# A change to a kernel

A Trainium2 kernel in raw Bass. Each change is traced through the code before it is run; then its result is given, and at the end why.

## The kernel

This version passes the check below. Parts that the changes do not touch are left out, as marked.

~~~python
from contextlib import ExitStack
from math import exp, factorial, log
import concourse.bass as bass
from concourse import mybir
ALU = mybir.AluOpType
ACT = mybir.ActivationFunctionType
AX = mybir.AxisListType
F32 = mybir.dt.float32
F16 = mybir.dt.float16
BF16 = mybir.dt.bfloat16
P = 128
EPS = 1e-5
MASKED = 1e30
LOG_OFFSET = 0.8916015625
LOG_SHIFT = -31.3262757157778
LOG_GAIN = exp(LOG_SHIFT)
ROOT_SHIFT = 5.930873622256664
ROOT_GAIN = -0.0019921336708390485
SQUARE_FLOOR = (log(1.0 + 1e-6 + LOG_OFFSET) + ROOT_SHIFT) ** 2
SINH = [1.0 / factorial(2 * k + 1) for k in range(8)]
def build(nc, a, out):
    x_d = a["L0_attn_x"]
    B, T, C = x_d.shape
    H = a["L0_attn_log_k"].shape[0]
    D = C // H
    E, _, F = a["L0_ffn_W1"].shape
    NT = T // P
    N = B * NT
    CH = C // P
    FC = F // P
    HPC = H // CH
    G = 4
    NG = H // G
    R3 = 3 * D
    QKW = 2 * C
    VAI = C + H + 1
    WCOL = QKW + VAI
    W = [P * (i + 1) for i in range(NT)]
    OFF = {3: 0, 2: 512, 0: 896, 1: 1024}
    SW = sum(W)
    REGIONS = [[3], [2, 0], [1]]
# ... lines 42 to 44 left out
    ROWS = 2 * P
    SLOTS = N + E - 1
    x2_d = nc.dram_tensor("x2_scratch", [B, P, NT, C], F32, kind="Internal").ap()
    BLOCKS = 2 * SLOTS
    SCALE = 128.0
    PER_E = CH * F
    PIECE = F
    WPIECES = 2 * E * PER_E // PIECE
    wp_d = nc.dram_tensor("weight_planes", [4, P, E * PER_E], F16, kind="Internal").ap()
    xm_d = nc.dram_tensor("rows_scratch", [N, P, C], F32, kind="Internal").ap()
    yr_d = nc.dram_tensor("results_scratch", [2 * N + BLOCKS, P, C], F32, kind="Internal").ap()
    with ExitStack() as top:
        def sem(name):
            return top.enter_context(nc.semaphore(name))
        def sb(ctx, name, shape, dt=F32):
            return ctx.enter_context(nc.sbuf_tensor(name, shape, dt))
        X = sb(top, "X", [P, N, C])
# ... lines 62 to 64 left out
        mis = top.enter_context(nc.psum_tensor("misc", [P, 512], F32))
        setup_pool = sem("setup_pool")
        passed = sem("passed")
        with ExitStack() as ctx:
            SUB = 4
            GROUPS = B * NG
            HEADS = B * H
            PERIOD = SUB * H
            STGS = 4
            LOADS = 16 * 2 * 6
            NPT = 5
            NXL = 2
            NYZ = 6
            SHIFT = 64.0
            POS = {0: (0, 0), 1: (512, 0), 3: (896, 384), 2: (1024, 0)}
            WT = sb(ctx, "WT", [P, CH, WCOL])
            WOT = sb(ctx, "WOT", [P, CH, C])
# ... lines 82 to 89 left out
            XI = sb(ctx, "XI", [P, NT, C])
            XR = sb(ctx, "XRa", [P, NT, C])
            xT = sb(ctx, "xT", [P, CH, T])
            QK = sb(ctx, "QK", [P, NT, QKW])
            SQ = sb(ctx, "SQ", [P, NT, 2 * H, D])
            HY = SQ
            QE = XI
            AI = sb(ctx, "AI", [P, 2, NT, H + 1])
# ... lines 98 to 103 left out
            QF = sb(ctx, "QFa", [P, 2, T])
            HI = sb(ctx, "HI", [P, 2, T], F16)
            LO = sb(ctx, "LO", [P, 2, T], F16)
            SST = sb(ctx, "SST", [P, STGS, 2, 2, T], F16)
            SMV = sb(ctx, "SMV", [P, STGS, 2, T], F16)
            VS = sb(ctx, "VSa", [P, 2, NT, H, 32])
            XL = sb(ctx, "XL", [P, NXL, SW])
            YZ = sb(ctx, "YZ", [P, NYZ, SW])
            PT = sb(ctx, "PTa", [P, NPT, SW])
            DG = sb(ctx, "DG", [P, 2, NT, P], F16)
            mn = sb(ctx, "mn", [P, 2, NT])
            yT = sb(ctx, "yTa", [P, T])
            Y = sb(ctx, "Y", [P, 2, NT, C])
            YT = xT
# ... lines 118 to 122 left out
            mP = [ctx.enter_context(nc.psum_tensor(f"mP{i}", [P, 512], F32)) for i in range(2)]
            SeP = [ctx.enter_context(nc.psum_tensor(f"SeP{i}", [P, 512], F32)) for i in range(2)]
            tP = [ctx.enter_context(nc.psum_tensor(f"tPa{i}", [P, 512], F32)) for i in range(2)]
            avP = ctx.enter_context(nc.psum_tensor("avP", [P, 512], F32))
            planes_d = nc.dram_tensor("planes_a_scratch", [2, 2, 4 * CH, P, T], F16, kind="Internal").ap()
            WL = PT[:, :, :].rearrange("p g w -> p (g w)")
            WQR = WL[:, 0:6 * C].rearrange("p (r c) -> p r c", r=6)
            WOR = WL[:, 6 * C:8 * C].rearrange("p (r c) -> p r c", r=2)
            WAR = WL[:, 8 * C:9 * C]
# ... lines 132 to 143 left out
                def _(sp):
                    sp.dma_start(WQR, a["L0_attn_Wqkv"].rearrange("(r p) c -> p r c", p=P)).then_inc(a_w_loaded, 16)
                    sp.dma_start(WOR, a["L0_attn_Wout"].rearrange("(r p) c -> p r c", p=P)).then_inc(a_w_loaded, 16)
                    sp.dma_start(WAR[0:H, :], a["L0_attn_Walpha"]).then_inc(a_w_loaded, 16)
                    sp.dma_start(WAR[H:H + 1, :], a["L0_attn_Wimp"]).then_inc(a_w_loaded, 16)
                    sp.dma_start(XI[:, :, :], x_t[0]).then_inc(x_loaded, 16)
# ... lines 150 to 207 left out
                    def chain(ins):
                        step[0] += 1
                        ins.then_inc(dve_a0, 1)
                        dve.wait_ge(dve_a0, step[0])
# ... lines 212 to 270 left out
            PIECES = [("x", 0, -72), ("x", 1, -69), ("q", 0, -66), ("q", 1, -63), ("q", 2, -60), ("q", 3, -57), ("a", 0, -54),
# ... lines 272 to 274 left out
            UNIT = {"e": 0, "k": CH, "h": 2 * CH}
            BEGIN = -84
            END = PERIOD * (B - 1) + 160
            def at_batch(n, offset):
                d = n - offset
                return d // PERIOD if d % PERIOD == 0 and 0 <= d // PERIOD < B else None
            def at_group(n, offset):
                d = n - offset
                return d // (SUB * G) if d % (SUB * G) == 0 and 0 <= d // (SUB * G) < GROUPS else None
            def at_pair(n, offset):
                d = n - offset
                return d // (2 * SUB) if d % (2 * SUB) == 0 and 0 <= d // (2 * SUB) < HEADS // 2 else None
            def at_norm(n, early, late):
                b = at_batch(n, late)
                if b is not None and b + 3 < B:
                    return b
                b = at_batch(n, early)
                return b if b is not None and b + 3 >= B else None
# ... lines 293 to 302 left out
            def pieces(n, delay, kinds):
                return [(kind, i, at_batch(n - delay, offset)) for kind, i, offset in PIECES
                        if kind in kinds and at_batch(n - delay, offset) is not None]
            with nc.Block() as block:
# ... lines 307 to 460 left out
                    def op(h, o, lo, hi):
                        if o % 2 == 0:
                            return SST[:, (h // 2) % STGS, o // 2, h % 2, lo:hi]
                        return SMV[:, (h // 2) % STGS, o // 2, lo:hi]
                    def value_rows(i, b, r):
                        for k in range(CH):
                            mm = pe.matmul(mis[:, r * C:(r + 1) * C], xT[:, k, (2 * i + r) * P:(2 * i + r + 1) * P],
                                           WT[:, k, QKW:QKW + C], start=(k == 0), stop=(k == CH - 1))
                        return mm
                    def output_rows(i, b, r):
                        for k in range(CH):
                            mm = pe.matmul(mis[:, r * C:(r + 1) * C], YT[:, k, (2 * i + r) * P:(2 * i + r + 1) * P],
                                           WOT[:, k, :], start=(k == 0), stop=(k == CH - 1))
                        return mm
# ... lines 475 to 585 left out
                def _(dve):
                    step = [0]
                    def chain(ins):
                        step[0] += 1
                        ins.then_inc(dve_a, 1)
                        dve.wait_ge(dve_a, step[0])
                    SS, A, MK, G1, R2, Q = (st[:, k, :] for k in (0, 2, 3, 4, 5, 6))
                    al = st[:, 8, 0:NT * (H + 1)].rearrange("p (i h) -> p i h", i=NT)
                    def by_tile(w):
                        return w.rearrange("p (i h) -> p i h", i=NT)
                    for n in range(BEGIN, END):
# ... lines 597 to 686 left out
                        for kind, i, b in pieces(n, 3, "w"):
                            dve.wait_ge(pb_out, nth[kind, i, b] + 1)
                            if i == 0 and b >= 1:
                                dve.wait_ge(rn_ready, b)
# ... lines 691 to 765 left out
        LG = sb(top, "LG", [P, N, E])
        gcol = sb(top, "gcol", [P, 4, CH])
        with ExitStack() as ctx:
            NP = H // 2
            TP = 2 * NT
            PAIRS = B * NP
            GROUPS = B * NG
            TILES = PAIRS * TP
            LAG = 4 * TP
            DEPTH = 64 + R3
            AUG = DEPTH + 2
            RING = 3
            HALF = NP // 2
            HALVES = 2 * B
            LOADS = 16 * 12
            SHIFT = 256.0
            RT = NT // 2
            WQ = sb(ctx, "WQ", [P, CH, 3 * C])
            WO = sb(ctx, "WO", [P, CH, C])
            WG = sb(ctx, "WG", [P, CH, E])
            XN = sb(ctx, "XN", [P, NT, C])
            hT = sb(ctx, "hT", [P, 2, CH, T])
            QF = sb(ctx, "QF", [P, 2 * CH, T])
            HI = sb(ctx, "HIb", [P, 2 * CH, T], F16)
            LO = sb(ctx, "LOb", [P, 2 * CH, T], F16)
            STQ = sb(ctx, "STQ", [P, RING, 2, HALF, T], F16)
            STK = sb(ctx, "STK", [P, RING, HALF, T], F16)
            VS = sb(ctx, "VS", [P, 2, NT * H * (D + 1) + 16])
            VV = VS[:, :, 0:NT * H * (D + 1)].rearrange("p s (r d) -> p s r d", d=D + 1)
            PT = sb(ctx, "PT", [P, 4, 2, NT, T])
            NM = sb(ctx, "NM", [P, 2, 2 * TP])
            NMR = sb(ctx, "NMR", [2 * TP, 2, 2, P], F16)
            nmf = sb(ctx, "nmf", [2 * TP, P])
            yT = sb(ctx, "yT", [P, T])
            Y = sb(ctx, "Yb", [P, 2, NT, C])
            rin = sb(ctx, "rinb", [P, NT, G])
            YT = sb(ctx, "YTb", [P, CH, T])
            X2 = sb(ctx, "X2", [P, NT, C])
            RS = sb(ctx, "RS", [P, NT, C])
            WST = X[:, 0:4, :].rearrange("p n c -> p (n c)")
            WHI = X[:, 4:6, :].rearrange("p n c -> p (n c)").bitcast(F16)
            WLO = X[:, 6:8, :].rearrange("p n c -> p (n c)").bitcast(F16)
# ... lines 808 to 811 left out
            shift_d = nc.dram_tensor("shift_scratch", [2, 2, 2 * TP, P], F16, kind="Internal").ap()
            planes_d = nc.dram_tensor("planes_scratch", [2, 2, 2 * CH, P, T], F16, kind="Internal").ap()
            sP = [ctx.enter_context(nc.psum_tensor(f"sP{i}", [P, 512], F32)) for i in range(2)]
            tP = [ctx.enter_context(nc.psum_tensor(f"tP{i}", [P, 512], F32)) for i in range(3)]
            avP = ctx.enter_context(nc.psum_tensor("avPb", [P, 512], F32))
            bank = [mis, ctx.enter_context(nc.psum_tensor("bankb", [P, 512], F32))]
            b_loaded = sem("b_loaded")
            b_set = sem("b_set")
            stg_set = sem("stg_set")
# ... lines 821 to 829 left out
            bank_full = sem("bank_full")
            bank_out = sem("bank_out")
            bhi = sem("bhi")
            blo = sem("blo")
            pl_stored = sem("pl_stored")
            staged = [sem(f"staged{i}") for i in range(RING)]
            s_full = sem("s_full")
            max_done = sem("max_done")
# ... lines 838 to 855 left out
            dve_b = sem("dve_b")
            def slot(step, t):
                return TP * step + t
            BEGIN = slot(-15, 0)
            END = slot(NP * (B - 1) + 26, 0)
            def at_batch(n, step, t):
                d = n - slot(step, t)
                b = d // (NP * TP)
                return b if d % (NP * TP) == 0 and 0 <= b < B else None
            def at_group(n, step, t):
                d = n - slot(step, t)
                g = d // (2 * TP)
                return g if d % (2 * TP) == 0 and 0 <= g < GROUPS else None
            def at_half(n, step, t):
                d = n - slot(step, t)
                k = d // (HALF * TP)
                return k if d % (HALF * TP) == 0 and 0 <= k < HALVES else None
            def at_piece(n, t):
                d = n - slot(NP + 25, t)
                return d // 9 if d % 9 == 0 and 0 <= d // 9 < WPIECES else None
            def piece_of(k):
                c, half = k // 2, k % 2
                e, at = c % E, (c % E) * PER_E + half * PIECE
                if c < E:
                    return a["L0_ffn_W1"][e].rearrange("(k p) f -> p k f", p=P)[:, half:half + 1, :], 0, at
                rows = FC // 2
                return a["L0_ffn_W2"][e].rearrange("(k p) c -> p k c", p=P)[:, rows * half:rows * (half + 1), :], 2, at
            USES = [("h", 0, -11, 0), ("h", 1, -11, 4), ("q", 0, -8, 1), ("q", 1, -8, 5), ("q", 2, -7, 1), ("q", 3, -7, 5),
                    ("v", 0, -2, 0), ("v", 1, -2, 4), ("y", 0, 18, 2), ("y", 1, 18, 6), ("w", 0, 19, 4), ("w", 1, 20, 0),
                    ("m", 0, 23, 0), ("m", 1, 23, 4), ("l", 0, 24, 7)]
            nth = {}
            for n in range(BEGIN, END):
                for kind, i, step, t in USES:
                    b = at_batch(n, step, t)
# ... lines 890 to 892 left out
            with nc.Block() as block:
                @block.sync
                def _(sp):
# ... lines 896 to 898 left out
                    for n, name in enumerate(["ln1_g", "ln1_b", "ln2_g", "ln2_b"]):
                        sp.dma_start(gcol[:, n, :], a["L0_ffn_" + name].rearrange("(k p) -> p k", p=P),
                                     allow_slow_non_contiguous=True).then_inc(b_loaded, 16)
                    sp.dma_start(WO[:, :, :], a["L0_ffn_Wo"].rearrange("(k p) c -> p k c", p=P)).then_inc(b_loaded, 16)
                    sp.dma_start(WG[:, :, :], a["L0_ffn_Wg"].rearrange("(k p) c -> p k c", p=P)).then_inc(b_loaded, 16)
                    for n in range(BEGIN, END):
                        k = at_piece(n, 0)
                        if k is not None:
                            if k == 0:
                                sp.wait_ge(stored_m, 32)
                                sp.wait_ge(bank_full, nth["m", 1, 1] + 1)
                            else:
                                sp.wait_ge(w_low, k)
# ... lines 912 to 920 left out
                        if g is not None:
# ... lines 922 to 927 left out
                            for par in range(2):
                                sp.dma_start(STQ[DEPTH:AUG, g // 2 % RING, par, p0:p0 + 2, :],
                                             shift_d[g % 2, :, TP * par:TP * par + TP, :].rearrange("r (q i) t -> r q (i t)", q=2)).then_inc(shifted[g % 2], 16)
                        b = at_batch(n, -6, 0)
                        if b is not None:
                            if b >= 2:
                                for k in (2 * b - 4, 2 * b - 3):
                                    sp.wait_ge(staged[k % RING], LOADS * (k // RING + 1))
                            sp.wait_ge(blo, 4 * b + 4)
                            sp.dma_start(planes_d[b % 2, 0].rearrange("u p t -> p u t"), HI[:, :, :]).then_inc(pl_stored, 16)
                            sp.dma_start(planes_d[b % 2, 1].rearrange("u p t -> p u t"), LO[:, :, :]).then_inc(pl_stored, 16)
                        k = at_half(n, -3, 1)
                        if k is not None:
                            b = k // 2
                            if k == 0:
                                sp.wait_ge(stg_set, 4)
                            sp.wait_ge(pl_stored, 32 * b + 32)
                            if k >= RING:
                                sp.wait_ge(t_full, HALF * TP * (k - RING + 1))
                            for par in range(2):
                                for jj, planes in [(0, (0, 0)), (1, (0, 1)), (2, (1, 0))]:
                                    dst = 64 * par + D * jj
                                    q, key = [planes_d[b % 2, planes[qk], CH * qk + k % 2].rearrange("(hh r d) t -> r d hh t", r=2, d=D)[par]
                                              for qk in range(2)]
                                    sp.dma_start(STQ[dst:dst + D, k % RING, par, :, :], q).then_inc(staged[k % RING], 16)
                                    sp.dma_start(STK[dst:dst + D, k % RING, :, :], key).then_inc(staged[k % RING], 16)
                        b = at_batch(n, 21, 6)
                        if b is not None:
# ... lines 956 to 963 left out
                def _(pool):
                    pool.memset(VS[:, :, NT * H * (D + 1):], 0.0).then_inc(b_set, 1)
                    pool.memset(VV[:, :, :, D:D + 1], 1.0).then_inc(b_set, 1)
                    for n in range(BEGIN, END):
                        b = at_batch(n, -13, 0)
                        if b is not None:
                            pool.wait_ge(nr1, b + 1)
                            if b >= 1:
                                pool.wait_ge(bank_full, nth["h", 1, b - 1] + 1)
                            for i in range(NT):
                                pool.tensor_scalar(XN[:, i, :], X[:, NT * b + i, :], rn[:, 0, 0, i:i + 1], rn[:, 0, 1, i:i + 1],
                                                   ALU.mult, ALU.add).then_inc(xn1, 1)
                            if b == 0:
                                pool.memset(STQ[:, :, :, :, :].rearrange("p g r q t -> p (g r q t)").bitcast(F32), 0.0).then_inc(stg_set, 1)
                        for u in range(2 * CH):
                            b = at_batch(n, -8 + u // 2, 4 + 3 * (u % 2))
                            if b is not None:
                                if u == 0 and b >= 1:
                                    pool.wait_ge(pl_stored, 32 * b)
                                pool.wait_ge(bank_out, nth["q", u, b] + 1)
                                pool.tensor_copy(HI[:, u, :], QF[:, u, :]).then_inc(bhi, 1)
                                pool.wait_ge(bhi, 4 * b + u + 1)
                                pool.tensor_tensor(LO[:, u, :], QF[:, u, :], HI[:, u, :], ALU.subtract).then_inc(blo, 1)
                        for half in range(2):
                            b = at_batch(n, 20, 4 * half)
                            if b is not None:
                                rows = slice(RT * half, RT * (half + 1))
                                xr = X[:, NT * b + RT * half:NT * b + RT * (half + 1), :]
                                pool.wait_ge(bank_out, nth["w", half, b] + 1)
                                pool.tensor_tensor(X2[:, rows, :], X2[:, rows, :], xr, ALU.add).then_inc(x2_ready, 1)
                                pool.wait_ge(x2_ready, 2 * b + half + 1)
# ... lines 995 to 1005 left out
                def _(act):
                    for n in range(BEGIN, END):
                        k = at_piece(n, 5)
                        if k is not None:
                            act.wait_ge(wst_loaded, 16 * (k + 1))
                            if k >= 1:
                                act.wait_ge(w_stored, 32 * k)
                            act.activation(WHI, WST, ACT.Copy, scale=SCALE).then_inc(w_high, 1)
                        x = n - LAG
                        if 0 <= x < TILES:
# ... lines 1016 to 1018 left out
                            act.wait_ge(t_full, x + 1)
                            act.activation(PT[:, p % 4, par, kt, :], tP[x % 3][:, :], ACT.Exp).then_inc(exp_done, 1)
                        g = at_group(n, 8, 0)
                        if g is not None:
                            act.wait_ge(av_full, g + 1)
                            if g >= 1:
                                act.wait_ge(yr_full, g)
                            act.activation(yT[:, :], avP[:, :], ACT.Copy).then_inc(yt_out, 1)
                        b = at_batch(n, -14, 1)
                        if b is not None:
                            act.wait_ge(var1, b + 1)
                            act.activation(sd[:, 0, :], mv[:, 0, :, 1], ACT.Sqrt, bias=epsc[:, :]).then_inc(sd1, 1)
# ... lines 1031 to 1034 left out
                        for kind, i, step, t in USES:
# ... lines 1036 to 1038 left out
                            u = nth[kind, i, b]
                            act.wait_ge(bank_full, u + 1)
                            src = bank[u % 2]
                            if kind == "h":
                                if u == 0:
                                    act.wait_ge(b_loaded, 144)
                                act.activation(hT[:, b % 2, i, :], src[:, :], ACT.Identity, scale=gcol[:, 0, i:i + 1],
                                               bias=gcol[:, 1, i:i + 1]).then_inc(bank_out, 1)
                            elif kind == "q":
                                if b >= 1:
                                    act.wait_ge(blo, 4 * (b - 1) + i + 1)
                                act.activation(QF[:, i, :], src[:, :], ACT.Copy,
                                               scale=float(D) ** -0.5 if i < CH else 1.0).then_inc(bank_out, 1)
                            elif kind == "v":
                                if b >= 2:
                                    act.wait_ge(av_full, NG * (b - 1))
                                act.activation(VV[:, b % 2, RT * H * i:RT * H * (i + 1), 0:D],
                                               src[:, :].rearrange("p (r d) -> p r d", d=D), ACT.Copy).then_inc(bank_out, 1)
                            elif kind == "y":
                                act.activation(YT[:, i, :], src[:, :], ACT.Copy).then_inc(bank_out, 1)
                            elif kind == "w":
                                if b >= 1:
                                    act.wait_ge(xn2, NT * b)
                                act.activation(X2[:, RT * i:RT * (i + 1), :].rearrange("p i c -> p (i c)"), src[:, :],
                                               ACT.Copy).then_inc(bank_out, 1)
                            elif kind == "m":
                                act.activation(YT[:, i, :], src[:, :], ACT.Identity, scale=gcol[:, 2, i:i + 1],
                                               bias=gcol[:, 3, i:i + 1]).then_inc(bank_out, 1)
                            else:
                                act.activation(LG[:, NT * b:NT * (b + 1), :].rearrange("p a e -> p (a e)"), src[:, 0:NT * E],
                                               ACT.Copy).then_inc(bank_out, 1)
                @block.tensor
                def _(pe):
                    pe.wait_ge(b_set, 2)
                    def turned(dst, rows, k):
                        for i in range(NT):
                            mm = pe.transpose(dst[:, i * P:(i + 1) * P], rows(i)[:, k * P:(k + 1) * P], ident[:, :])
                        return mm
                    for n in range(BEGIN, END):
                        if 0 <= n < TILES:
                            p, i, par = n // TP, n % TP // 2, n % 2
                            k, q = p // HALF, p % HALF
                            if n % (HALF * TP) == 0:
                                pe.wait_ge(staged[k % RING], LOADS * (k // RING + 1))
                            if n >= 2:
                                pe.wait_ge(max_done, n - 1)
                            pe.matmul(sP[n % 2][:, :], STQ[0:DEPTH, k % RING, par, q, i * P:(i + 1) * P],
                                      STK[0:DEPTH, k % RING, q, :], start=True, stop=True).then_inc(s_full, 1)
                        x = n - LAG
                        if 0 <= x < TILES:
# ... lines 1089 to 1095 left out
                            pe.matmul(tP[x % 3][:, :], STK[0:AUG, k % RING, q, kt * P:(kt + 1) * P],
                                      STQ[0:AUG, k % RING, par, q, :], start=True, stop=True).then_inc(t_full, 1)
                        g = at_group(n, 2, 6)
                        if g is not None:
# ... lines 1100 to 1105 left out
                        for kt in range(NT):
# ... lines 1107 to 1110 left out
                            if kt == 0:
# ... lines 1112 to 1114 left out
                                if g % NG == 0:
                                    pe.wait_ge(bank_out, nth["v", 1, b] + 1)
                                pe.wait_ge(exp_done, 2 * TP * (g + 1))
                            for j in range(G):
# ... lines 1119 to 1127 left out
                                mm = pe.transpose(avP[:, i * P:(i + 1) * P], yT[:, i * P:(i + 1) * P], ident[:, :])
                            mm.then_inc(yr_full, 1)
                        for kind, i, step, t in USES:
                            b = at_batch(n, step, t)
                            if b is None:
                                continue
                            u = nth[kind, i, b]
                            if u >= 2:
                                pe.wait_ge(bank_out, u - 1)
                            dst = bank[u % 2]
                            if kind == "h":
                                pe.wait_ge(xn1, NT * (b + 1))
                                mm = turned(dst, lambda r: XN[:, r, :], i)
                            elif kind == "q":
                                pe.wait_ge(bank_out, nth["h", 1, b] + 1)
                                if b == 0 and i == 0:
                                    pe.wait_ge(b_loaded, 144)
                                for k in range(CH):
                                    mm = pe.matmul(dst[:, :], WQ[:, k, i * P:(i + 1) * P], hT[:, b % 2, k, :],
                                                   start=(k == 0), stop=(k == CH - 1))
                            elif kind == "v":
# ... lines 1149 to 1155 left out
                            elif kind == "w":
                                pe.wait_ge(bank_out, nth["y", 1, b] + 1)
                                for r in range(RT):
                                    for k in range(CH):
# ... lines 1160 to 1164 left out
                            else:
                                pe.wait_ge(bank_out, nth["m", 1, b] + 1)
                                for r in range(NT):
                                    for k in range(CH):
                                        mm = pe.matmul(dst[:, r * E:(r + 1) * E], YT[:, k, r * P:(r + 1) * P], WG[:, k, :],
                                                       start=(k == 0), stop=(k == CH - 1))
                            mm.then_inc(bank_full, 1)
                @block.vector
                def _(dve):
                    steps = [0]
                    def chain(ins):
                        steps[0] += 1
                        ins.then_inc(dve_b, 1)
                        dve.wait_ge(dve_b, steps[0])
                    def stats(which, row, i):
                        chain(dve.bn_stats(bst[:, which, i, :], row))
                        return dve.bn_aggr(mv[:, which, i, :], bst[:, which, i, :])
                    def scales(which):
                        chain(dve.reciprocal(rn[:, which, 0, :], sd[:, which, :]))
                        return dve.scalar_tensor_tensor(rn[:, which, 1, :], mv[:, which, :, 0], -1.0, rn[:, which, 0, :],
                                                        ALU.mult, ALU.mult)
                    for n in range(BEGIN, END):
                        if n == slot(-14, 4):
                            dve.memset(STK[0:64, :, :, :].rearrange("p g q t -> p (g q t)").bitcast(F32), 0.0).then_inc(stg_set, 1)
                            dve.memset(STK[64:96, :, :, :].rearrange("p g q t -> p (g q t)").bitcast(F32), 0.0).then_inc(stg_set, 1)
                            dve.memset(STK[96:128, :, :, :], SHIFT).then_inc(stg_set, 1)
                        k = at_piece(n, 7)
                        if k is not None:
                            dve.wait_ge(w_high, k + 1)
                            dve.scalar_tensor_tensor(WLO, WST, SCALE, WHI, ALU.mult, ALU.subtract).then_inc(w_low, 1)
                        if 0 <= n < TILES:
                            p, i, par = n // TP, n % TP // 2, n % 2
# ... lines 1197 to 1201 left out
                            dve.tensor_reduce(NM[:, g % 2, col:col + 1], sP[n % 2][:, :], AX.X, ALU.max,
                                              negate=True).then_inc(max_done, 1)
                        g = at_group(n, 2, 7)
                        if g is not None:
# ... lines 1206 to 1209 left out
                            chain(dve.tensor_copy(NMR[:, g % 2, 0, :], nmf[:, :]))
                            dve.tensor_tensor(NMR[:, g % 2, 1, :], nmf[:, :], NMR[:, g % 2, 0, :], ALU.subtract).then_inc(nmr_done, 1)
                        g = at_group(n, 8, 4)
                        if g is not None:
                            dve.wait_ge(yr_full, g + 1)
                            b, at = g // NG, G * (g % NG) * D
                            if g % NG == 0 and b >= 2:
                                dve.wait_ge(bank_full, nth["y", 1, b - 2] + 1)
                            av = avP[:, :].rearrange("p (i j d) -> p i j d", i=NT, j=G)
                            chain(dve.reciprocal(rin[:, :, :], av[:, :, :, D]))
# ... lines 1220 to 1246 left out
        with ExitStack() as ctx:
            WHOLE = 12582912.0
            COLS = 2 * N
            KEYS = N // 2
            counts = [KEYS, SLOTS, P, BLOCKS, 1, COLS, BLOCKS, E]
            NUMS = sum(counts)
# ... lines 1253 to 1259 left out
            with ExitStack() as early:
                HS = sb(early, "HS", [P, 2, F])
                HT = sb(early, "HT", [P, 2, F])
                rowhot = sb(early, "rowhot", [P, COLS, P], BF16)
            H32 = sb(ctx, "H32", [P, 4, 2, ROWS])
            HH = sb(ctx, "HH", [P, 2, FC, ROWS], F16)
            HL = sb(ctx, "HL", [P, 2, FC, ROWS], F16)
            XS = sb(ctx, "XS", [P, 2, 2, C])
            YS = sb(ctx, "YS", [P, 2, 2, C])
            XT = sb(ctx, "XT", [P, CH, ROWS])
# ... lines 1270 to 1276 left out
            src = sb(ctx, "src", [P, BLOCKS], mybir.dt.uint32)
            dst = sb(ctx, "dst", [P, BLOCKS], mybir.dt.uint32)
# ... lines 1279 to 1283 left out
            XH = sb(ctx, "XH", [P, 2, CH, ROWS], F16)
            XLO = sb(ctx, "XLO", [P, 2, CH, ROWS], F16)
# ... lines 1286 to 1293 left out
            hP = [ctx.enter_context(nc.psum_tensor(f"hP{i}", [P, 512], F32)) for i in range(4)]
            yP = [ctx.enter_context(nc.psum_tensor(f"yP{i}", [P, 512], F32)) for i in range(2)]
# ... lines 1296 to 1345 left out
            LOOPS = (SLOTS - 3) // 2
# ... lines 1347 to 1384 left out
                    def gather(j):
                        s = j % 2
                        if j >= 2:
                            pool.wait_ge(xt_full, j + 1)
                        for h in range(2):
                            pool.indirect_dma_start(out=XS[:, s, h, :], out_offset=None, in_=xm_d.rearrange("s p c -> (s p) c"),
                                                    in_offset=bass.IndirectOffsetOnAxis(ap=src[:, 2 * j + h:2 * j + h + 1], axis=0)).then_inc(xs_loaded[s], 16)
                    def scatter(j):
                        s = j % 2
                        pool.wait_ge(ys_ready, j + 3)
                        for h in range(2):
                            pool.indirect_dma_start(out=yr_d.rearrange("s p c -> (s p) c"),
                                                    out_offset=bass.IndirectOffsetOnAxis(ap=dst[:, 2 * j + h:2 * j + h + 1], axis=0),
                                                    in_=YS[:, s, h, :], in_offset=None).then_inc(ys_stored[s], 16)
# ... lines 1399 to 1416 left out
                    def turned(s, full, free):
                        act.wait_ge(xt_full, full)
                        act.wait_ge(xh_ready, free)
                        for k in range(CH):
                            ins = act.activation(XT[:, k, :], mis[:, k * ROWS:(k + 1) * ROWS], ACT.Identity,
                                                 scale=gcol[:, 2, k:k + 1], bias=gcol[:, 3, k:k + 1])
                        ins.then_inc(xt_out, 1)
                    def gelu(e, full, free):
                        for f in range(FC):
                            b = f // 2
                            if f % 2 == 0:
                                act.wait_ge(h_full, full + b)
                                act.wait_ge(hl_ready, free + b)
                            ins = act.activation(H32[:, b, f % 2, :], hP[b][:, (f % 2) * ROWS:(f % 2 + 1) * ROWS], ACT.Gelu_apprx_tanh,
                                                 bias=B1T[:, bass.ds(e * FC + f, 1)], scale=1.0 / SCALE)
                            if f % 2 == 1:
                                ins.then_inc(h_out, 1)
                    def expert_of(j):
                        return act.value_load(expert[0:1, bass.ds(j, 1)], min_val=0, max_val=E - 1)
# ... lines 1436 to 1448 left out
                    def normal(b):
                        act.wait_ge(scale_ready, b + 1)
                        for i in range(NT):
                            z = X[:, NT * b + i, :]
                            act.activation(z, z, ACT.Identity, scale=sd[:, b % 2, 1, i:i + 1], bias=sd[:, b % 2, 2, i:i + 1]).then_inc(o_ready, 1)
# ... lines 1454 to 1482 left out
                    def turn(s, loads, free):
                        pe.wait_ge(xs_loaded[s], loads)
                        pe.wait_ge(xh_ready, free)
                        for k in range(CH):
                            for h in range(2):
                                mm = pe.transpose(mis[:, k * ROWS + h * P:k * ROWS + (h + 1) * P], XS[:, s, h, k * P:(k + 1) * P], ident[:, :])
                        mm.then_inc(xt_full, 1)
# ... lines 1490 to 1518 left out
                    def expert_of(j):
                        return pe.value_load(expert[0:1, bass.ds(j, 1)], min_val=0, max_val=E - 1)
# ... lines 1521 to 1539 left out
                    def chain(ins):
                        step[0] += 1
                        ins.then_inc(dve_c, 1)
                        dve.wait_ge(dve_c, step[0])
# ... lines 1544 to 1549 left out
                    def over_e(v):
                        return v.unsqueeze(2).broadcast_to([P, N, E])
# ... lines 1552 to 1557 left out
                    def prefix(src, bufs, n, at):
                        d, turn = 1, 0
                        while d < n:
                            dst = bufs[turn]
                            chain(dve.tensor_copy(at(dst, 0, d), at(src, 0, d)))
                            chain(dve.tensor_tensor(at(dst, d, n), at(src, d, n), at(src, 0, n - d), ALU.add))
                            src, turn, d = dst, 1 - turn, 2 * d
                        return src
# ... lines 1566 to 1601 left out
                    def hot(out, numbers, width, at0, half):
                        return dve.tensor_tensor(out, numbers.unsqueeze(1).broadcast_to([P, N, width]),
                                                 pos[:, at0, half].unsqueeze(2).broadcast_to([P, N, width]), ALU.is_equal)
# ... lines 1605 to 1645 left out
                    def split_x(s, out, done, order):
                        dve.wait_ge(xt_out, out)
                        dve.wait_ge(h_full, done)
                        dve.tensor_copy(XH[:, s, :, :], XT[:, :, :]).then_inc(mid, 1)
                        dve.wait_ge(mid, order)
                        dve.tensor_tensor(XLO[:, s, :, :], XT[:, :, :], XH[:, s, :, :], ALU.subtract).then_inc(xh_ready, 1)
                    def split_h(s, out, done, order):
                        dve.wait_ge(y_full, done)
                        for b in range(4):
                            dve.wait_ge(h_out, out + b)
                            dve.tensor_copy(HH[:, s, 2 * b:2 * b + 2, :], H32[:, b, :, :]).then_inc(mid, 1)
                            dve.wait_ge(mid, order + b)
                            dve.tensor_tensor(HL[:, s, 2 * b:2 * b + 2, :], H32[:, b, :, :], HH[:, s, 2 * b:2 * b + 2, :],
                                              ALU.subtract).then_inc(hl_ready, 1)
                    def result(s, full, stored):
                        dve.wait_ge(y_full, full)
                        if stored is not None:
                            dve.wait_ge(ys_stored[s], stored)
                        dve.tensor_scalar(YS[:, s, :, :].rearrange("p h c -> p (h c)"), yP[s][:, :], 1.0 / SCALE, None, ALU.mult).then_inc(ys_ready, 1)
# ... lines 1665 to 1667 left out
                    def pair(q, first):
                        for s in range(2):
                            split_h(1 - s, 8 * q + (4 * s + 5), 2 * q + (s + 2), 10 * q + (5 * s + 8))
                            split_x(s, 2 * q + (s + 3), 8 * q + (4 * s + 12), 10 * q + (5 * s + 12))
                            result(s, 2 * q + (s + 3), None if first else 32 * q)
# ... lines 1673 to 1682 left out
                    def invert(b):
                        dve.wait_ge(sd3, b + 1)
                        dve.reciprocal(sd[:, b % 2, 1, :], sd[:, b % 2, 0, :]).then_inc(inv_done, 1)
                    def offset(b):
                        dve.wait_ge(inv_done, b + 1)
                        dve.scalar_tensor_tensor(sd[:, b % 2, 2, :], mv[:, b % 2, :, 0], -1.0, sd[:, b % 2, 1, :],
                                                 ALU.mult, ALU.mult).then_inc(scale_ready, 1)
# ... lines 1690 to 1712 left out
def kernel(**inputs):
# ... lines 1714 to 1718 left out
    for name, value in inputs.items():
# ... lines 1720 to 1723 left out
        args[name] = nc.dram_tensor(f"in_{name}", v.shape, mybir.dt.from_np(v.dtype), kind="ExternalInput").ap()
    shape = inputs["L0_attn_x"].shape
    out = nc.dram_tensor("out_x", shape, F32, kind="ExternalOutput").ap()
# ... lines 1727 to 1729 left out
~~~

## The check

Each version is built for the chip and then run in the instruction-level simulator with its race detector on. The run must end, and the outputs must be finite and agree with the reference within bounds. A version can fail by a data race, a semaphore race, a deadlock, NaN or inf, wrong values, a read of memory that it has not written, or a refusal by the build. The simulator fills memory that was never written with NaN and refuses most reads of bytes that still belong to an earlier tile.

## Change 1, to the kernel above

~~~diff
--- before.py
+++ after.py
@@ -1,3 +1,4 @@
+import struct
 from contextlib import ExitStack
 from math import exp, factorial, log
 import concourse.bass as bass
@@ -779,6 +780,7 @@
             HALVES = 2 * B
             LOADS = 16 * 12
             SHIFT = 256.0
+            SHIFT_PAIR = struct.unpack("<f", struct.pack("<ee", SHIFT, SHIFT))[0]
             RT = NT // 2
             WQ = sb(ctx, "WQ", [P, CH, 3 * C])
             WO = sb(ctx, "WO", [P, CH, C])
@@ -880,9 +882,17 @@
                     return a["L0_ffn_W1"][e].rearrange("(k p) f -> p k f", p=P)[:, half:half + 1, :], 0, at
                 rows = FC // 2
                 return a["L0_ffn_W2"][e].rearrange("(k p) c -> p k c", p=P)[:, rows * half:rows * (half + 1), :], 2, at
-            USES = [("h", 0, -11, 0), ("h", 1, -11, 4), ("q", 0, -8, 1), ("q", 1, -8, 5), ("q", 2, -7, 1), ("q", 3, -7, 5),
+            def staging(k, par):
+                views = []
+                for jj, planes in [(0, (0, 0)), (1, (0, 1)), (2, (1, 0))]:
+                    q, key = [planes_d[k // 2 % 2, planes[qk], CH * qk + k % 2].rearrange("(hh r d) t -> r d hh t", r=2, d=D)[par]
+                              for qk in range(2)]
+                    views.append((64 * par + D * jj, q, key))
+                return views
+            USES = [("h", 0, -11, 0), ("h", 1, -11, 4), ("q", 0, -8, 1), ("q", 2, -8, 5), ("q", 1, -7, 1), ("q", 3, -7, 5),
                     ("v", 0, -2, 0), ("v", 1, -2, 4), ("y", 0, 18, 2), ("y", 1, 18, 6), ("w", 0, 19, 4), ("w", 1, 20, 0),
                     ("m", 0, 23, 0), ("m", 1, 23, 4), ("l", 0, 24, 7)]
+            QORDER = [0, 2, 1, 3]
             nth = {}
             for n in range(BEGIN, END):
                 for kind, i, step, t in USES:
@@ -928,8 +938,16 @@
                             for par in range(2):
                                 sp.dma_start(STQ[DEPTH:AUG, g // 2 % RING, par, p0:p0 + 2, :],
                                              shift_d[g % 2, :, TP * par:TP * par + TP, :].rearrange("r (q i) t -> r q (i t)", q=2)).then_inc(shifted[g % 2], 16)
+                        if n == slot(-7, 0):
+                            sp.wait_ge(blo, 2)
+                            sp.dma_start(planes_d[0, 0, 0:2 * CH:2].rearrange("u p t -> p u t"), HI[:, 0:2 * CH:2, :]).then_inc(pl_stored, 16)
+                            sp.dma_start(planes_d[0, 1, 0:2 * CH:2].rearrange("u p t -> p u t"), LO[:, 0:2 * CH:2, :]).then_inc(pl_stored, 16)
+                        if n == slot(-6, 0):
+                            sp.wait_ge(blo, 4)
+                            sp.dma_start(planes_d[0, 0, 1:2 * CH:2].rearrange("u p t -> p u t"), HI[:, 1:2 * CH:2, :]).then_inc(pl_stored, 16)
+                            sp.dma_start(planes_d[0, 1, 1:2 * CH:2].rearrange("u p t -> p u t"), LO[:, 1:2 * CH:2, :]).then_inc(pl_stored, 16)
                         b = at_batch(n, -6, 0)
-                        if b is not None:
+                        if b is not None and b >= 1:
                             if b >= 2:
                                 for k in (2 * b - 4, 2 * b - 3):
                                     sp.wait_ge(staged[k % RING], LOADS * (k // RING + 1))
@@ -941,14 +959,13 @@
                             b = k // 2
                             if k == 0:
                                 sp.wait_ge(stg_set, 4)
-                            sp.wait_ge(pl_stored, 32 * b + 32)
+                                sp.wait_ge(pl_stored, 32)
+                            else:
+                                sp.wait_ge(pl_stored, 32 * b + 64)
                             if k >= RING:
                                 sp.wait_ge(t_full, HALF * TP * (k - RING + 1))
-                            for par in range(2):
-                                for jj, planes in [(0, (0, 0)), (1, (0, 1)), (2, (1, 0))]:
-                                    dst = 64 * par + D * jj
-                                    q, key = [planes_d[b % 2, planes[qk], CH * qk + k % 2].rearrange("(hh r d) t -> r d hh t", r=2, d=D)[par]
-                                              for qk in range(2)]
+                            for par in range(2 if k > 0 else 1):
+                                for dst, q, key in staging(k, par):
                                     sp.dma_start(STQ[dst:dst + D, k % RING, par, :, :], q).then_inc(staged[k % RING], 16)
                                     sp.dma_start(STK[dst:dst + D, k % RING, :, :], key).then_inc(staged[k % RING], 16)
                         b = at_batch(n, 21, 6)
@@ -975,14 +992,14 @@
                                                    ALU.mult, ALU.add).then_inc(xn1, 1)
                             if b == 0:
                                 pool.memset(STQ[:, :, :, :, :].rearrange("p g r q t -> p (g r q t)").bitcast(F32), 0.0).then_inc(stg_set, 1)
-                        for u in range(2 * CH):
-                            b = at_batch(n, -8 + u // 2, 4 + 3 * (u % 2))
-                            if b is not None:
-                                if u == 0 and b >= 1:
-                                    pool.wait_ge(pl_stored, 32 * b)
+                        for j, u in enumerate(QORDER):
+                            b = at_batch(n, -8 + j // 2, 4 + 3 * (j % 2))
+                            if b is not None and b >= 1:
+                                if j == 0:
+                                    pool.wait_ge(pl_stored, 32 * b + 32)
                                 pool.wait_ge(bank_out, nth["q", u, b] + 1)
                                 pool.tensor_copy(HI[:, u, :], QF[:, u, :]).then_inc(bhi, 1)
-                                pool.wait_ge(bhi, 4 * b + u + 1)
+                                pool.wait_ge(bhi, 4 * b + j + 1)
                                 pool.tensor_tensor(LO[:, u, :], QF[:, u, :], HI[:, u, :], ALU.subtract).then_inc(blo, 1)
                         for half in range(2):
                             b = at_batch(n, 20, 4 * half)
@@ -1024,6 +1041,12 @@
                             if g >= 1:
                                 act.wait_ge(yr_full, g)
                             act.activation(yT[:, :], avP[:, :], ACT.Copy).then_inc(yt_out, 1)
+                        if n == slot(-3, 1):
+                            act.wait_ge(stg_set, 4)
+                            act.wait_ge(pl_stored, 32)
+                            for dst, q, key in staging(0, 1):
+                                act.dma_start(STQ[dst:dst + D, 0, 1, :, :], q).then_inc(staged[0], 16)
+                                act.dma_start(STK[dst:dst + D, 0, :, :], key).then_inc(staged[0], 16)
                         b = at_batch(n, -14, 1)
                         if b is not None:
                             act.wait_ge(var1, b + 1)
@@ -1042,11 +1065,16 @@
                             if kind == "h":
                                 if u == 0:
                                     act.wait_ge(b_loaded, 144)
+                                if b == 1 and i == 0:
+                                    act.wait_ge(bank_out, nth["q", 3, 0] + 1)
                                 act.activation(hT[:, b % 2, i, :], src[:, :], ACT.Identity, scale=gcol[:, 0, i:i + 1],
                                                bias=gcol[:, 1, i:i + 1]).then_inc(bank_out, 1)
                             elif kind == "q":
-                                if b >= 1:
-                                    act.wait_ge(blo, 4 * (b - 1) + i + 1)
+                                if b == 0:
+                                    act.activation(HI[:, i, :], src[:, :], ACT.Copy,
+                                                   scale=float(D) ** -0.5 if i < CH else 1.0).then_inc(bhi, 1)
+                                    continue
+                                act.wait_ge(blo, 4 * (b - 1) + QORDER.index(i) + 1)
                                 act.activation(QF[:, i, :], src[:, :], ACT.Copy,
                                                scale=float(D) ** -0.5 if i < CH else 1.0).then_inc(bank_out, 1)
                             elif kind == "v":
@@ -1128,6 +1156,9 @@
                                 mm = pe.transpose(avP[:, i * P:(i + 1) * P], yT[:, i * P:(i + 1) * P], ident[:, :])
                             mm.then_inc(yr_full, 1)
                         for kind, i, step, t in USES:
+                            if kind == "q" and at_batch(n - 2, step, t) == 1:
+                                pe.matmul(bank[nth["q", i, 1] % 2][:, :], WQ[:, 1, i * P:(i + 1) * P], hT[:, 1, 1, :],
+                                          start=False, stop=True).then_inc(bank_full, 1)
                             b = at_batch(n, step, t)
                             if b is None:
                                 continue
@@ -1142,6 +1173,9 @@
                                 pe.wait_ge(bank_out, nth["h", 1, b] + 1)
                                 if b == 0 and i == 0:
                                     pe.wait_ge(b_loaded, 144)
+                                if b == 1:
+                                    pe.matmul(dst[:, :], WQ[:, 0, i * P:(i + 1) * P], hT[:, b % 2, 0, :], start=True, stop=False)
+                                    continue
                                 for k in range(CH):
                                     mm = pe.matmul(dst[:, :], WQ[:, k, i * P:(i + 1) * P], hT[:, b % 2, k, :],
                                                    start=(k == 0), stop=(k == CH - 1))
@@ -1187,7 +1221,14 @@
                         if n == slot(-14, 4):
                             dve.memset(STK[0:64, :, :, :].rearrange("p g q t -> p (g q t)").bitcast(F32), 0.0).then_inc(stg_set, 1)
                             dve.memset(STK[64:96, :, :, :].rearrange("p g q t -> p (g q t)").bitcast(F32), 0.0).then_inc(stg_set, 1)
-                            dve.memset(STK[96:128, :, :, :], SHIFT).then_inc(stg_set, 1)
+                            dve.memset(STK[96:128, :, :, :].rearrange("p g q t -> p (g q t)").bitcast(F32), SHIFT_PAIR).then_inc(stg_set, 1)
+                        for j, u in enumerate(QORDER):
+                            if n == slot(-8 + j // 2, 3 + 4 * (j % 2)):
+                                dve.wait_ge(bhi, j + 1)
+                                dve.scalar_tensor_tensor(LO[:, u, :], bank[nth["q", u, 0] % 2][:, :], float(D) ** -0.5 if u < CH else 1.0,
+                                                         HI[:, u, :], ALU.mult, ALU.subtract).then_inc(blo, 1)
+                                dve.wait_ge(blo, j + 1)
+                                dve.engine_nop().then_inc(bank_out, 1)
                         k = at_piece(n, 7)
                         if k is not None:
                             dve.wait_ge(w_high, k + 1)
~~~

### Trace

1. The diff, in its order.
 - `struct` and `SHIFT_PAIR`: one fp32 value holding two fp16 copies of 256.
 - `staging(k, par)`: the same views as the old inline list.
 - `USES`: q1 and q2 swap places. `QORDER = [0, 2, 1, 3]`.
 - sync: batch 0's planes are stored at slot(-7,0) (units 0, 2) and slot(-6,0) (units 1, 3), four DMAs on `pl_stored`. The old store runs for b >= 1. Staging waits are now 32 for k = 0 and `32 * b + 64` otherwise; par 1 of k = 0 leaves this queue.
 - gpsimd: the HI/LO split runs only for b >= 1, with `pl_stored` at 32b+32.
 - scalar: par 1 staging of k = 0; HI of batch 0 written from PSUM on `bhi`; an extra `bank_out` wait at h0 of batch 1.
 - tensor: batch 1's q matmuls are split over n and n+2.
 - vector: packed memset of STK[96:128]; LO of batch 0 read from PSUM; `bank_out` raised by `engine_nop`.

2. Sizes. `av` splits 512 columns as NT·G·d. With T = 512 (one full PSUM bank per T-wide matmul), NT = 4 and TP = 8. `(hh r d)` covers 128 rows with hh = HALF, and DEPTH = 64 + 3D must stay below 126 with D < 32. D = 16, H = 16, NP = 8, HALF = 4, CH = 2 fit. One batch is 64 slots.

3. SHIFT_PAIR. fp16 256 is 0x5C00, and the word 0x5C005C00 is a finite fp32, about 1.4e17, kept exactly by a Python float. Every word in a T-wide fp16 row is whole. `stg_set` still totals 4 (pool 1, vector 3). The bytes equal the old ones.

4. Batch 0 split. ACT waits `bank_full`, writes HI[:, i] as fp16 to SBUF and raises `bhi`. At j = 0 DVE waits `bhi` 1, at j = 3 `bhi` 4; it reads the same bank by `nth["q", u, 0] % 2`. Is this a PSUM collision between ACT and DVE? `bhi` is attached to the activation, so ACT's read has completed. PE reuses the bank only after `bank_out` u-1, raised after `dve.wait_ge(blo, j + 1)`. The nop's increment follows the wait on the LO instruction's completion, so the Trainium skill's warning about increments on a nop (PSUM page) is met. One PSUM tensor input and one SBUF input is legal. Closed.

5. Mixed producers of `bank_out`. h0, h1 of batch 0 come from ACT (values 1, 2), then the DVE nops give 3 to 6. Could ACT's h0 of batch 1, whose use is at n = -24, raise it first? `act.wait_ge(bank_out, nth["q", 3, 0] + 1)` is 6. No other use falls between -51 and -24 (v0 is at -16). Closed. `bhi` and `blo` pass from ACT/DVE to Pool; Pool's first batch-1 trip waits `pl_stored` 64, which needs all four stores and so `blo` 4. Closed.

6. Split matmuls of batch 1. Starts are at n = 1, 5, 9, 13 and finishes at 3, 7, 11, 15. Does another use take the bank or reorder `bank_full` in between? Modulo 64 the others sit at 40, 44, 48, 52, 18, 22, 28, 32, 56, 60 and 7 ("l"). The "l" use first appears at n = 199, so not here. `sP` matmuls are in other banks, and start clears bits only in its own bank. hT[:, 1] is next written by batch 3 at n = 106. ACT blocks at n = 3 until PE has issued its finishing matmul of n = 3, which needs `max_done` 2 from DVE and staging issued at n = -23. No cycle is printed.

7. Staging counts. `staged[0]` gets six DMAs from sync and six from scalar, 192 = LOADS. k = 3 returns to ring 0 after `t_full` 32, which follows PE's wait for those 192. Closed.

8. `pl_stored` totals. Batch 0 gives 64, each later batch 32. Pool's wait at b = 1 is 64 and at b = 2 is 96, all stores issued so far. k = 1 runs at n = 9 and waits 64; batch 1's store comes at n = 16, so this is also a full total. k = 2 at n = 41 waits 96, again full.

9. k = 0, in detail. On sync the order is:
 - n = -56: `sp.wait_ge(blo, 2)`, store HI even (+16), store LO even (+16).
 - n = -48: `sp.wait_ge(blo, 4)`, store HI odd (+16), store LO odd (+16).
 - n = -23: `sp.wait_ge(pl_stored, 32)`, then loads from `planes_d[0, 0 or 1, 0]` and `[..., 2]`, written by the even stores.

 Does 32 mean the even pair has landed? Four DMAs worth 64 may be in flight at this wait. Nothing between n = -56 and n = -48 waits on `pl_stored`; `blo` 4 says only that LO was computed. Early engine increments of HI odd can fill the count while LO even is unfinished on other engines: partial engine counts can mix. The Trainium skill (DMA page) says DMA completion is not FIFO per issuing engine, and warns that two DMAs sharing one semaphore can meet a wait before the earlier one lands.

10. Does another wait close it? `stg_set` 4 concerns memsets. For k = 0 `k >= RING` is false. Lines 912 to 920 are left out, but nothing printed there concerns these stores, and g = 0's shift store comes later. The scalar queue has the same hole: `act.wait_ge(stg_set, 4)`, `act.wait_ge(pl_stored, 32)`, with no order to the odd stores at all. From there the odd stores may be before or after the wait. In the old version both DMAs of batch 0 summed to the awaited 32, so the count had one meaning; the new 32 is half of 64.

11. Consequence. The wait can be met by different increments, and the DRAM read of the even planes is then unordered with its store. In simulated time the even pair may well land first, since vector work separates the pairs, so values may be right, but the ordering is not proven. The semaphore fault comes ahead of the data race because the ambiguity is in the wait itself.

12. Weighing. PSUM sharing, the split accumulation, ring counts and the packed memset all close. The one open fault is `pl_stored` at 32 on both queues. The forecast is a semaphore race there; the remaining chance is that the detector treats stores from one queue as ordered.

Verdict before the run: it fails with a semaphore race (chance of passing: 27 in 100).

### Result

The version failed with a semaphore race.

~~~text
SemaphoreRace: SP (I-14917) increments semaphore 167:pl_stored from 32 to 48 and is not ordered after Activation (I-15863)'s wait for it >= 32, which can be met by SP (I-14914) (incremented it to 16), SP (I-14915) (incremented it to 32) and also by SP (I-14915) (incremented it to 32) and this update: on hardware the wait may pass after either.
~~~

## Trying a fix

Steps 9 and 10 found it: I-14917, an odd store, takes `pl_stored` from 32 to 48 unordered with the scalar wait for 32. Making sync wait for 32 before the odd stores orders their increments after those counted, for both queues, without another semaphore or changed totals.

~~~diff
--- before.py
+++ after.py
@@ -944,4 +944,5 @@
                             sp.dma_start(planes_d[0, 1, 0:2 * CH:2].rearrange("u p t -> p u t"), LO[:, 0:2 * CH:2, :]).then_inc(pl_stored, 16)
                         if n == slot(-6, 0):
+                            sp.wait_ge(pl_stored, 32)
                             sp.wait_ge(blo, 4)
                             sp.dma_start(planes_d[0, 0, 1:2 * CH:2].rearrange("u p t -> p u t"), HI[:, 1:2 * CH:2, :]).then_inc(pl_stored, 16)
~~~

When the new wait passes, only the two even stores have been issued, so 32 is their full total and both have landed. The odd stores can then no longer help to meet either staging wait for 32. Later totals stay 64, 96 and so on. The even stores depend on nothing after the new wait, so no cycle arises. The remaining risk is a second fault hidden behind this one, in the strided stores or the split matmuls. Chance of passing: 80 in 100.

The patched version passed the check.

The pass shows that neither wait for 32 races now. The message named only the scalar wait; that the sync wait had the same fault is read from the code. The patched version was not run on a chip. It cures the fault with more order than the data needs: the odd stores use other planes, yet sync now holds them until the even pair has landed, so that overlap is given up. The rest of the change and its totals on `pl_stored` stay. No hunk was tested alone.

## Why change 1 failed

An increment that a wait did not count is safe when ordered after the wait or after the counted increments, and here neither held; the skill's DMA page adds that completion is not FIFO per issuing engine. The old kernel waited `32 * b + 32`, a full total: batch 1's stores needed `blo` 8, behind Pool's `pl_stored` wait. A chip could read stale plane data; that damage was not run.

The trace in hindsight. The forecast was right, and steps 9 and 10 decided it.

Step 2's "below 126" is one too strict: `AUG = DEPTH + 2` within 128 partitions allows DEPTH up to 126. Its D = 16 and H = 16 are a fit; the body of `setup_inputs` is not printed.

Step 10 leaned on left-out lines when dismissing other waits; the message confirms that none protects the scalar wait. The pass of the patched version supports steps 3 to 7 in the simulator only. The totals in step 8, and the Pool wait of 64 in step 5, hold in the patched version too, since it adds a wait and changes no count.

To carry over. When one batch of DMA stores is split into parts on a shared semaphore, check for each wait that every increment it does not count is ordered after the wait or after the increments that it counts. A wait for only the first part can be given its own semaphore, or the later part can be issued after a wait for the first part's count.
